# A change to a kernel

A Trainium2 kernel in raw Bass. Each change is traced through the code before it is run; then its result is given, and at the end why.

## The inputs

The reference program's inputs, by name, type and shape:

~~~text
x: float32 [4, 256, 256]
fside_BxSxS_0: float32 [4, 256, 256]
cond_512: float32 [4, 64]
L0_cond_w: float32 [256]
L0_cond_u: float32 [256]
L0_attn_w_qkv: float32 [256, 8192]
L0_attn_w_z: float32 [256, 4096]
L0_attn_w_b: float32 [256, 32]
L0_attn_w_a: float32 [256, 32]
L0_attn_conv_w: float32 [8192, 4]
L0_attn_dt_bias: float32 [32]
L0_attn_a_log: float32 [32]
L0_attn_norm_w: float32 [128]
L0_attn_w_out: float32 [4096, 256]
L0_cond2_w: float32 [256]
L0_cond2_u: float32 [256]
L0_ffn_gate_w: float32 [64, 256]
L0_ffn_gate_bias: float32 [64]
L0_ffn_w1: float32 [64, 64, 256]
L0_ffn_w2: float32 [64, 256, 64]
L0_ffn_shared_up: float32 [256, 256]
L0_ffn_shared_down: float32 [256, 256]
L1_cond_w: float32 [256]
L1_cond_u: float32 [256]
L1_attn_W_in: float32 [1024, 256]
L1_attn_conv_w: float32 [512, 512]
L1_attn_W_x: float32 [160, 512]
L1_attn_W_dt: float32 [512, 128]
L1_attn_b_dt: float32 [512]
L1_attn_D: float32 [512]
L1_attn_W_out: float32 [256, 512]
L1_cond2_w: float32 [256]
L1_cond2_u: float32 [256]
L1_ffn_w_router: float32 [256, 8]
L1_ffn_w_fc: float32 [8, 256, 256]
L1_ffn_w_proj: float32 [8, 256, 256]
~~~

## The kernel

This version passes the check below. Parts that the changes do not touch are left out, as marked.

~~~python
from contextlib import ExitStack
import concourse.bass as bass
from concourse import mybir
ALU = mybir.AluOpType
ACT = mybir.ActivationFunctionType
F32 = mybir.dt.float32
BF16 = mybir.dt.bfloat16
AX_X = mybir.AxisListType.X
ds = bass.ds
P = 128
B, T, C = 4, 256, 256
CT = C // P
NT = B * T
TT = NT // P
HALF = 512
NH = NT // HALF
NGATES = 4
NKH, NVH, HD = 16, 32, 128
GK, GV = 2, 4
NG = NKH // GK
NF = 2 * GK + GV
KS = 4
PAIRS = GV * B
SB = 32
# ... lines 25 to 28 left out
class Chain:
    def __init__(self, eng, sem, base=0):
        self.eng, self.sem, self.base, self.n = eng, sem, base, 0
    def __call__(self, ins):
        self.need(self.issue(ins))
    def issue(self, ins):
        self.n += 1
        ins.then_inc(self.sem, 1)
        return self.n
    def need(self, n):
        self.eng.wait_ge(self.sem, self.base + n)
def halves(h):
    return slice(h * HALF, (h + 1) * HALF)
def by_seq(ap, nb=B):
    return ap.rearrange("p (b t) -> p b t", b=nb)
def front_phase(nc, ctx, a, env, keep):
    xT, rT, ident, ones, cols = env["xT"], env["rT"], env["ident"], env["ones"], env["cols"]
    gate_dram, sem = env["gate_dram"], env["sem"]
# ... lines 47 to 66 left out
    banks = env["banks"]
# ... lines 68 to 75 left out
    decay_in = sem("decay_in")
    ba_full, beta_read, e_ready, l_ready, ga_ready = (
        sem(n) for n in ("ba_full", "beta_read", "e_ready", "l_ready", "ga_ready"))
    mag_ready, g3_ready, cols_full, rows_full = (
        sem(n) for n in ("mag_ready", "g3_ready", "cols_full", "rows_full"))
# ... lines 81 to 87 left out
    def decay_tensor(pe):
        pe.wait_ge(decay_in, 96)
        ba = banks[0][:].rearrange("p (t n) -> p t n", t=TT)
        for tt in range(TT):
            for c in range(CT):
                last = pe.matmul(ba[:, tt, :], rT[:, c, tt * P:(tt + 1) * P], wba[:, c, :],
# ... lines 94 to 145 left out
    side_in, gate_out, gate_ready = (sem(n) for n in ("side_in", "gate_out", "gate_ready"))
    tsum_ready, fm_ready, uk_ready, own_ready, own_used, den_ready, ln_ready, rec_ready = (
        sem(n) for n in ("tsum_ready", "fm_ready", "uk_ready", "own_ready", "own_used", "den_ready", "ln_ready",
                         "rec_ready"))
    tf_ready, dw_ready, ew_ready, ek_ready, euk_ready, r_ready = (
        sem(n) for n in ("tf_ready", "dw_ready", "ew_ready", "ek_ready", "euk_ready", "r_ready"))
    dve_step, pool_step = sem("front_dve_step"), sem("front_pool_step")
# ... lines 153 to 206 left out
    def vector(dve):
# ... lines 208 to 220 left out
        def scans(k):
            i, c = k // CT, k % CT
            for b in range(B):
                s = slice(b * T, (b + 1) * T)
                dec = decay[:, i, c, b:b + 1].to_broadcast([P, T])
                for to, of, way in ((num[:, k % 2, :], ekv, 1), (den[:, k % 2, :], ek, 1), (nb, ekv, -1), (db, ek, -1)):
                    last = dve.tensor_tensor_scan(to[:, s][:, ::way], dec, of[:, c, s][:, ::way],
# ... lines 228 to 237 left out
        def finish(k):
# ... lines 239 to 243 left out
            for b in range(B):
                s = slice(b * T, (b + 1) * T)
# ... lines 246 to 254 left out
        dve.tensor_tensor(rT[:], sig[:], gate[:, 0, :, :], ALU.mult).then_inc(r_ready, 1)
        early, middle, late = decay_vector(dve, step)
        scans(2)
        early()
        combine(2)
        middle()
        scans(3)
        finish(2)
        combine(3)
        late()
        finish(3)
        dve.sem_inc(gate_ready, 1)
    def tensor(pe):
        pe.wait_ge(consts_in, 16)
        pe.wait_ge(r_ready, 1)
        decay_tensor(pe)
    return dict(sync=sync, tensor=tensor, scalar=scalar, vector=vector, gpsimd=gpsimd)
# ... lines 272 to 281 stand in the diff
    beta, neg_g, rows, eye3, mask, identb = (
        keep[k] for k in ("beta", "neg_g", "rows", "eye3", "mask", "identb"))
    ident = env["ident"]
    def sb(name, shape, dt=F32):
        return ctx.enter_context(nc.sbuf_tensor(name, shape, dt))
    wf = sb("wf", [P, CT, NF, P])
    wz = sb("wz", [P, CT, GV, P])
    wo = sb("wo", [P, GV, C])
    taps_all, taps = sb("taps_all", [P, NG, NF, KS]), sb("taps", [P, NF, KS])
    norm_w = sb("norm_w", [P, 1])
    conv = sb("conv", [P, HF, HALF])
    feat = sb("feat", [P, 2 * GK, NT])
    sel = sb("sel", [96, GV, P], BF16)
    gcol, bcol, ccol = (sb(n, [P, GV, TT]) for n in ("gcol", "bcol", "ccol"))
    sq, rs = sb("sq", [P, 3, HALF]), sb("rs", [P, 3, HALF])
    qsq = sb("qsq", [P, GK, NT])
    lk, u2, iu = (sb(n, [P, GK, TT]) for n in ("ln_k2", "u2", "inv_u"))
    z = sb("z", [P, GV, TT, HD])
    m = sb("m", [P, PAIRS, 6 * P])
    by_tile = m[:].rearrange("p n (t x) -> p n t x", t=2)
    tmp = sb("tmp", [P, SB * SB])
    dec = [t[:, r * 3 * P:(r + 1) * 3 * P] for t in (tmp[:], qsq[:].rearrange("p k x -> p (k x)")) for r in range(2)]
    ksq = tmp[:].rearrange("p (h x) -> p h x", h=NH)
    blocks = sq[:].rearrange("p n x -> p (n x)")[:, 0:SB * SB].rearrange("p (n i) -> p n i", n=PAIRS * 2)
    invT, invU = blocks, tmp[:].rearrange("p (n c) -> p n c", n=PAIRS * 2)
    mt = sb("mt", [P, SB, SB])
    xp = mt[:].rearrange("p (v k) c -> p v k c", v=GV)
    inv = rs[:].rearrange("p n x -> p (n x)")[:, 0:SB * SB].rearrange("p (i c) -> p i c", i=SB)
    t64 = sb("t64", [P, PAIRS * 2, 2 * SB])
    pT = sb("pT", [P, PAIRS * 2, P])
    zs = sb("zs", [P, GV, NT])
    wf_in, wz_in, wo_in, small_in = (sem(n) for n in ("wf_in", "wz_in", "wo_in", "small_in"))
    proj_full, turn_full, gram_full, decay_full, gate_full, stage_full, cross_full, mix_full, rms_full, knorm_full, \
        out_full = (sem(n + "_full") for n in (
            "proj", "turn", "gram", "decay", "gate", "stage", "cross", "mix", "rms", "knorm", "out"))
    conv0_ready, feat_ready, qsq_ready, ksq_ready, lk_done, u_ready, dec_ready, zs_ready, z_ready, evicted, sq_ready, \
        ln_done, rs_ready = (sem(n) for n in (
            "conv0_ready", "feat_ready", "qsq_ready", "ksq_ready", "lk_done", "u_ready", "dec_ready", "zs_ready",
            "z_ready", "evicted", "sq_ready", "ln_done", "rs_ready"))
    taps_ready, tapped, conv_ready, sel_ready, heads_done, m_ready, mt_ready, inv_step, tr_ready, crossed, og_ready, \
        out_added = (sem(n) for n in (
            "taps_ready", "tapped", "conv_ready", "sel_ready", "heads_done", "m_ready", "mt_ready", "inv_step",
# ... lines 324 to 329 stand in the diff
    def m_diag(v, k):
        return by_tile[:, v * B + k // 2, k % 2, 2 * P:3 * P]
    def groups(eng, group):
        group(0, True, False)
        with eng.Fori(1, NG - 1) as g:
            group(g, False, False)
        group(NG - 1, False, True)
    def sync(sp):
        def load_features(p):
            sp.dma_start(wf[:], a["wf"][ds(p, 1), :, :, :, :].rearrange("o p c f n -> (o p) c f n")).then_inc(wf_in, 16)
        sp.dma_start(taps_all[:], a["taps"]).then_inc(small_in, 16)
        sp.dma_start(norm_w[:], a["norm_w"].rearrange("(p o) -> p o", o=1)).then_inc(small_in, 16)
        load_features(0)
        def group(g, first, last):
            sp.wait_ge(sel_ready, g + 1)
            sp.dma_start(wz[:], a["wz"][ds(g, 1), :, :, :, :].rearrange("o p c f n -> (o p) c f n")).then_inc(wz_in, 16)
# ... lines 346 to 368 stand in the diff
            for tt in range(TT):
                last = pe.matmul(banks[6 + kh][:, tt:tt + 1], ksq[:, tt // 4, tt % 4 * P:(tt % 4 + 1) * P],
                                 ones[:, 0:1], start=True, stop=True)
            last.then_inc(knorm_full, 1)
        def rms(g, n):
            pe.wait_ge(sum_ready, g * NU + n + 1)
            pe.matmul(banks[6 + n % 2][:], ones[:], sq[:, n % 3, :], start=True, stop=True).then_inc(rms_full, 1)
        def output(g, u, b, v):
            c, h = u // NH, u % NH
            if v == 0:
                pe.wait_ge(wo_in, (g + 1) * 16)
            pe.wait_ge(gated, g * NU + NH * v + h + 1)
            ins = pe.matmul(banks[b][:], wo[:, v, c * P:(c + 1) * P], zs[:, v, halves(h)],
                            start=(v == 0), stop=(v == GV - 1))
            if v == GV - 1:
                ins.then_inc(out_full, 1)
        def gram(g, n):
            kh, s = n // B, n % B
            b0, b1 = (2, 3) if n % 2 == 0 else (0, 1)
            qk = feat[:, 2 * kh:2 * kh + 2, :]
            t0, t1 = s * T, s * T + P
            pe.matmul(banks[b0][:], feat[:, 2 * kh + 1, t0:t1], qk[:, :, t0:t0 + T], start=True, stop=True)
            pe.matmul(banks[b1][:, 0:2 * P], feat[:, 2 * kh + 1, t1:t1 + P], qk[:, :, t1:t1 + P],
                      start=True, stop=True).then_inc(gram_full, 1)
        def decay(g, n):
            kh, s = n // B, n % B
            t0, t1 = s * T, s * T + P
            for r in range(2):
# ... lines 397 to 400 left out
                pe.matmul(e[:, 0:T], sel[:, 2 * kh + r, :], rows[:, t0:t0 + T], start=True, stop=False,
                          skip_group_check=True)
                pe.matmul(e[:, T:T + P], sel[:, 2 * kh + r, :], rows[:, t1:t1 + P], start=False, stop=False,
# ... lines 404 to 407 left out
        def turn_v(g, n):
            pe.wait_ge(feat_ready, g * NF * NH + HF + n + 1)
# ... lines 410 to 413 left out
        def gate(g, n):
            v, h = n // NH, n % NH
            for c in range(CT):
                last = pe.matmul(banks[n % 4][:], wz[:, c, v, :], rT[:, c, halves(h)],
                                 start=(c == 0), stop=(c == CT - 1))
            last.then_inc(gate_full, 1)
        def below32(v):
            for k in range(TT):
                for q in (0, 64):
                    last = pe.matmul(banks[2 + v][q + SB:q + 2 * SB, k * SB:(k + 1) * SB],
                                     m_diag(v, k)[q:q + SB, q + SB:q + 2 * SB], invU[q:q + SB, v * TT + k, :],
                                     start=True, stop=True, skip_group_check=True)
            last.then_inc(stage_full, 1)
        def merge32(v):
            for k in range(TT):
                n, at = v * TT + k, slice(k * SB, (k + 1) * SB)
                for q in (0, 64):
                    r = slice(q + SB, q + 2 * SB)
                    last = pe.matmul(banks[2 + v][q:q + SB, at], xp[r, v, k, :], invT[r, n, :], start=True, stop=True,
                                     skip_group_check=True)
                last = pe.matmul(banks[2 + v][SB:2 * SB, at], invT[SB:2 * SB, n, :], xp[SB:2 * SB, v, k, :],
                                 start=True, stop=True, skip_group_check=True)
            last.then_inc(stage_full, 1)
        lo, hi = slice(0, 64), slice(64, 128)
        def below64(v, k):
            return pe.matmul(banks[2 + v][hi, k * 64:(k + 1) * 64], m_diag(v, k)[lo, hi], t64[lo, v * TT + k, :],
                             start=True, stop=True, skip_group_check=True)
        def merge64(v, k):
            return pe.matmul(banks[2 + v][lo, k * 64:(k + 1) * 64], t64[hi, v * TT + k, :], pT[hi, v * TT + k, hi],
                             start=True, stop=True, skip_group_check=True)
        def solve(v, t):
            for s in range(B):
                last = pe.matmul(banks[2 + v][:, s * HD:(s + 1) * HD], pT[:, v * TT + 2 * s + t, :],
                                 z[:, v, 2 * s + t, :], start=True, stop=True)
            last.then_inc(stage_full, 1)
# ... lines 449 to 463 left out
        def group(g, first, last_group):
            p = g + 1
            before = g * NU
            EV = g * EVICTS
            pe.wait_ge(feat_ready, g * NF * NH + HF)
            if not first:
                pe.wait_ge(og_ready, before - 2)
            gram(g, 0)
            pe.wait_ge(conv_ready, (g + 1) * NF * NH)
            gram(g, 1)
            pe.wait_ge(sel_ready, g + 1)
            if first:
# ... lines 476 to 480 left out
            for n in range(1, GK * B):
# ... lines 482 to 485 left out
                if not first:
# ... lines 487 to 491 left out
            if not first:
                output(g - 1, 1, 5, 3)
                for u in (2, 3):
                    pe.wait_ge(dec_ready, g * PAIRS + 13 + u)
                    for v in range(GV):
                        output(g - 1, u, 4 + u, v)
            pe.wait_ge(wz_in, (g + 1) * 16)
            for n in range(NU):
                if n == 0:
                    pe.wait_ge(m_ready, (g + 1) * PAIRS)
                if n >= 4:
                    pe.wait_ge(zs_ready, g * NU + n - 3)
                gate(g, n)
            for n in range(NU):
                if n < 2:
                    pe.wait_ge(zs_ready, g * NU + n + 7)
                elif n < 4:
                    if not first:
                        pe.wait_ge(out_added, g * 4 + n - 5)
                else:
# ... lines 512 to 584 stand in the diff
                        pe.wait_ge(ln_done, g * NU + n - 3)
                    elif not last_group:
                        pe.wait_ge(lk_done, p * GK + n - 1)
                    else:
                        pe.wait_ge(out_added, g * 4 + n - 3)
                    rms(g, n - 2)
            for n in (NU - 2, NU - 1):
                pe.wait_ge(ln_done, g * NU + n - 1)
                rms(g, n)
        pe.wait_ge(env["consts_in"], 16)
        pe.wait_ge(env["consts_set"], 3)
        for n in range(HF):
            project_qk(0, n)
# ... lines 598 to 604 stand in the diff
            if u < 2:
                pe.wait_ge(og_ready, NG * NU - 1 + u)
            else:
                pe.wait_ge(ln_done, NG * NU - 3 + u)
            for v in range(GV):
# ... lines 610 to 616 stand in the diff
            act.activation(conv[:, n % HF, :], banks[b][:], ACT.Copy,
                           scale=taps[:, n // NH, KS - 1:KS]).then_inc(conv0_ready, 1)
        def silu(p, n):
            out = feat[:, n // NH, halves(n % NH)] if n < HF else conv[:, n - HF, :]
            act.wait_ge(conv_ready, p * NF * NH + n + 1)
            act.activation(out, conv[:, n % HF, :], ACT.Silu).then_inc(feat_ready, 1)
        def square_k(p, kh):
            act.wait_ge(feat_ready, p * NF * NH + 4 * kh + 4)
            for h in range(NH):
                act.activation(ksq[:, h, :], feat[:, 2 * kh + 1, halves(h)], ACT.Square).then_inc(ksq_ready, 1)
        def root_k(p, kh):
            act.wait_ge(knorm_full, p * GK + kh + 1)
            act.activation(lk[:, kh, :], banks[6 + kh][:, 0:TT], ACT.Ln, bias=EPS).then_inc(lk_done, 1)
            act.wait_ge(lk_done, p * GK + kh + 1)
            act.activation(u2[:, kh, :], lk[:, kh, :], ACT.Exp, scale=-1.0)
            act.activation(iu[:, kh, :], lk[:, kh, :], ACT.Exp, scale=0.5).then_inc(u_ready, 1)
        def square_q(g, first):
            if not first:
                act.wait_ge(sum_ready, g * NU)
            for kh in range(GK):
                for h in range(NH):
                    act.activation(qsq[:, kh, halves(h)], feat[:, 2 * kh, halves(h)], ACT.Square,
                                   scale=KQ ** 0.5).then_inc(qsq_ready, 1)
        def decays(g, first, n):
# ... lines 641 to 649 left out
        def take_blocks(g, kh, seqs, after):
            act.wait_ge(m_ready, g * PAIRS + after)
            t0, t1 = 2 * seqs[0], 2 * seqs[-1] + 2
            for q in range(4):
                r = slice(q * SB, (q + 1) * SB)
                to = blocks[r, :, :].rearrange("p (v t) i -> p v t i", v=GV)
                of = by_tile[r, :, :, 2 * P + q * SB:2 * P + (q + 1) * SB].rearrange("p (v s) t i -> p v (s t) i", v=GV)
                act.activation(to[:, 2 * kh:2 * kh + 2, t0:t1, :], of[:, 2 * kh:2 * kh + 2, t0:t1, :],
                               ACT.Copy).then_inc(blocks_ready, 1)
        def root(g, first, n):
            if n >= 3:
                act.wait_ge(gated, g * NU + n - 2)
            elif not first:
                act.wait_ge(gated, g * NU)
            act.wait_ge(rms_full, g * NU + n + 1)
            act.activation(rs[:, n % 3, :], banks[6 + n % 2][:], ACT.Ln, scale=1.0 / HD, bias=EPSQ).then_inc(ln_done, 1)
            act.wait_ge(ln_done, g * NU + n + 1)
            act.activation(rs[:, n % 3, :], rs[:, n % 3, :], ACT.Exp, scale=-0.5).then_inc(rs_ready, 1)
        def take_v(g, n):
            v, h = n // NH, n % NH
            act.wait_ge(turn_full, g * NU + n + 1)
            for t in range(4):
                tt = 4 * h + t
                last = act.activation(z[:, v, tt, :], banks[2 + n % 4][:, t * P:(t + 1) * P], ACT.Copy,
                                      scale=iu[:, v // 2, tt:tt + 1])
# ... lines 675 to 681 stand in the diff
            def take_silu(n):
                if not last_group:
                    silu(p, n)
            act.wait_ge(sel_ready, g + 1)
            for n in range(GK * B):
                decays(g, first, n)
                if n == 5:
                    take_blocks(g, 0, range(0, 4), 8)
            take_blocks(g, 1, range(0, 2), 12)
            take_blocks(g, 1, range(2, 4), 16)
            for n in range(HF, NF * NH):
                silu(g, n)
            square_q(g, first)
            for n in range(NU):
                act.wait_ge(gate_full, g * NU + n + 1)
                act.activation(zs[:, n // NH, halves(n % NH)], banks[n % 4][:], ACT.Silu).then_inc(zs_ready, 1)
            act.wait_ge(u_ready, (g + 1) * GK)
            for n in range(NU):
# ... lines 700 to 751 stand in the diff
                if not last_group:
                    if n == 2:
                        root_k(p, 0)
                        square_k(p, 1)
                    if n == 3:
                        root_k(p, 1)
                take_tap(HF + n)
                if n < 2:
                    take_silu(6 + n)
                if n == 0 and not last_group:
                    square_k(p, 0)
                if n == 1:
                    act.preload_act_table_set("natural_log_exp_and_others")
                if n >= 2:
                    root(g, first, n - 2)
            root(g, first, NU - 2)
            root(g, first, NU - 1)
        act.wait_ge(small_in, 32)
        act.wait_ge(taps_ready, 1)
        for n in range(HF):
            own_tap(0, n)
            if n >= 1:
                silu(0, n - 1)
        for n in range(NU):
            own_tap(0, HF + n)
            if n == 0:
                silu(0, HF - 1)
        act.preload_act_table_set("natural_log_exp_and_others")
        for kh in range(GK):
            square_k(0, kh)
            root_k(0, kh)
        groups(act, group)
    def vector(dve):
        def take_taps(p):
            if not isinstance(p, int) or p > 0:
# ... lines 787 to 793 stand in the diff
            dve.wait_ge(conv0_ready, p * NF * NH + n + 1)
            for k in range(1, KS):
                if k > 1:
                    dve.wait_ge(tapped, (p * NF * NH + n) * 2 + k - 1)
                dve.scalar_tensor_tensor(acc[:, :, k:], src[:, :, 0:T - k], taps[:, n // NH, KS - 1 - k:KS - k],
                                         acc[:, :, k:], ALU.mult, ALU.add).then_inc(
                                             tapped if k < KS - 1 else conv_ready, 1)
        def add_output(g, u, b):
            c, h = u // NH, u % NH
            dve.wait_ge(out_full, g * 4 + u + 1)
            dve.tensor_tensor(xT[:, c, halves(h)], xT[:, c, halves(h)], banks[b][:], ALU.add).then_inc(out_added, 1)
        def take_heads(p):
            hs = ds(p * GV, GV)
            dve.tensor_copy(gcol[:], neg_g[:, :, hs].rearrange("p t h -> p h t"))
            dve.tensor_copy(bcol[:], beta[:, :, hs].rearrange("p t h -> p h t")).then_inc(heads_done, 1)
            dve.tensor_copy(sel[:], eye3[:, hs].unsqueeze(2).to_broadcast([96, GV, P])).then_inc(sel_ready, 1)
# ... lines 810 to 819 left out
        def group(g, first, last_group):
            p = g + 1
            if not last_group:
                take_taps(p)
            dve.wait_ge(heads_done, g * 2 + 2)
            if not first:
                normalize(g - 1, 6)
                normalize(g - 1, 7)
            for n in range(GK * B):
                kh, s = n // B, n % B
                b0, b1 = (2, 3) if n % 2 == 0 else (0, 1)
                dve.wait_ge(gram_full, g * GK * B + n + 1)
                for r in range(2):
                    v, d = 2 * kh + r, dec[(2 * n + r) % 4]
                    dve.wait_ge(dec_ready, g * PAIRS + 2 * n + r + 1)
                    to = m[:, v * B + s, :]
                    dve.scalar_tensor_tensor(to[:, 0:2 * T].rearrange("p (a i) -> p a i", a=2),
                                             banks[b0][:].rearrange("p (a i) -> p a i", a=2),
                                             ccol[:, v, 2 * s:2 * s + 1],
                                             d[:, 0:T].unsqueeze(1).to_broadcast([P, 2, T]), ALU.mult, ALU.mult)
                    dve.scalar_tensor_tensor(to[:, 2 * T:].rearrange("p (a i) -> p a i", a=2),
                                             banks[b1][:, 0:T].rearrange("p (a i) -> p a i", a=2),
                                             ccol[:, v, 2 * s + 1:2 * s + 2],
                                             d[:, T:].unsqueeze(1).to_broadcast([P, 2, P]), ALU.mult, ALU.mult)\
# ... lines 844 to 852 stand in the diff
            for j in range(SB - 1):
                n = SB - 1 - j
                t = tmp[:, 0:n * (j + 1)].rearrange("p (i c) -> p i c", i=n)
                below = inv[:, j + 1:, 0:j + 1]
                if j > 0:
# ... lines 858 to 865 stand in the diff
                if not last_group:
# ... lines 867 to 881 stand in the diff
                fill(HF + n)
                if n >= 2:
                    normalize(g, n - 2)
            if not last_group:
                scale_heads(p)
        dve.wait_ge(small_in, 32)
        take_taps(0)
        for n in range(NF * NH):
            convolve(0, n)
        take_heads(0)
        scale_heads(0)
        groups(dve, group)
        for n in (6, 7):
            normalize(NG - 1, n)
        for u, b in enumerate((4, 5, 6, 7)):
            add_output(NG - 1, u, b)
    def gpsimd(pool):
        pool.memset(t64[:], 0.0).then_inc(zeroed, 1)
        pool.memset(pT[:], 0.0).then_inc(zeroed, 1)
        def add(g, n):
            pool.wait_ge(sq_ready, g * NU + n + 1)
            out = sq[:, n % 3, :]
            pool.tensor_tensor(out, out, qsq[:, n // 4, halves(n % NH)], ALU.add).then_inc(sum_ready, 1)
        def multiply(g, n):
            out = zs[:, n // NH, halves(n % NH)]
            pool.wait_ge(og_ready, g * NU + n + 1)
            pool.tensor_tensor(out, out, rs[:, n % 3, :], ALU.mult).then_inc(gated, 1)
        def group(g, first):
            if not first:
                pool.wait_ge(gated, g * NU)
                pool.wait_ge(tr_ready, g * TURNS)
                pool.sem_inc(pool_passed, 1)
            pool.memset(inv, 0.0).then_inc(inv_zero, 1)
# ... lines 915 to 922 stand in the diff
                pool.tensor_copy(pT[r, :, r], invT[r, :, :]).then_inc(placed, 1)
            pool.wait_ge(qsq_ready, (g + 1) * 4)
            for n in range(NU):
                add(g, n)
                if n >= 2:
                    multiply(g, n - 2)
            for n in (NU - 2, NU - 1):
                multiply(g, n)
        group(0, True)
        with pool.Fori(1, NG) as g:
            group(g, False)
    return dict(sync=sync, tensor=tensor, scalar=scalar, vector=vector, gpsimd=gpsimd)
def late_gates(nc, ctx, a, env, named):
    def sb(n, shape, dt=F32):
# ... lines 937 to 945 left out
    f = sb("slice", [P, T])
# ... lines 947 to 983 left out
    def part(dve, k, u):
        step = Chain(dve, step_done, BEFORE_SLICES + k * SLICE_STEPS)
        step.n = (0, 2, 2, 4, 5, 6, 10, 11)[u]
        if u == 0:
# ... lines 988 to 993 left out
            dve.sem_inc(ex_ready, 1)
# ... lines 995 to 998 left out
        elif u in (3, 4):
            to_num, to_den, way = ((nf, df, 1), (nb, db, -1))[u - 3]
            for g in range(G):
                dec = now[:, g:g + 1].to_broadcast([P, T])
                for to, of in ((to_num, ekv[:]), (to_den, ex[:, 0, :])):
                    last = dve.tensor_tensor_scan(to[:, g, ::way], dec, of[:, ::way], 0.0, ALU.mult, ALU.add)
# ... lines 1005 to 1019 left out
def moe_phase(nc, ctx, a, env, which):
    sem, banks, xT, rT, ones, ident = (env[k] for k in ("sem", "banks", "xT", "rT", "ones", "ident"))
    name = f"ffn{which}_"
    E, TOP = ((64, 6), (8, 2))[which]
# ... lines 1024 to 1029 left out
    def named(n):
        return sem(name + n)
# ... lines 1032 to 1034 left out
    LOGITS = 3
    UNWEIGHTED = 2 * NS
    chunk = sb("chunk", [P, 2, 4, 2 * P])
    EA = E if 3 * E <= P else 40
    KA, KB = 3 * EA, 3 * (E - EA)
# ... lines 1040 to 1050 left out
    w3_of = [(slice(0, EA), w3[:, :, 0:KA].rearrange("p t (n e) -> p t n e", n=3))]
    if KB:
        w3_of.append((slice(EA, E), w3[:, :, KA:].rearrange("p t (n e) -> p t n e", n=3)))
# ... lines 1054 to 1065 left out
    w_ready, wT_full, wT_ready, wTb_ready, dve_step, spread_ready, pool_passed = (
        named(n) for n in ("w_ready", "wT_full", "wT_ready", "wTb_ready", "dve_step", "spread_ready", "pool_passed"))
# ... lines 1068 to 1072 left out
    def sync(sp):
        if which == 0:
            for h in range(NH):
                sp.dma_start(gate[:, :, halves(h)], env["gate_dram"][:, :, halves(h)]).then_inc(gate_in[h], 16)
# ... lines 1077 to 1079 left out
        def load(c, slot, low=False):
# ... lines 1081 to 1085 left out
            else:
                of, n = (rows[EA:E, :], E - EA) if low else (rows[0:EA, :], EA)
                for i in range(3):
                    sp.dma_start(spread[i * n:(i + 1) * n, slot, :], of).then_inc(chunk_in[slot], 16)
# ... lines 1090 to 1108 left out
    def gpsimd(pool):
# ... lines 1110 to 1115 left out
        def cast(k, j):
            slot = (FIRST + j) % 2
            pool.wait_ge(chunk_in[slot], k * ARRIVED + ((FIRST + j) // 2 + 1) * ARRIVED)
            pool.sem_inc(pool_passed, 1)
# ... lines 1120 to 1131 left out
    def scalar(act):
# ... lines 1133 to 1135 left out
        for h in range(NH):
            act.activation(sig[:, :, halves(h)], xT[:, :, halves(h)], ACT.Sigmoid).then_inc(sig_ready, 1)
        act.wait_ge(logits_full, 1)
        src = banks[LOGITS][:, 0:TT * E].rearrange("p (t e) -> p t e", t=TT)
        if which == 0:
            act.activation(sc[:], src, ACT.Sigmoid).then_inc(scores_ready, 1)
# ... lines 1142 to 1146 left out
        if KB:
# ... lines 1148 to 1150 left out
            act.activation(wTb[:, 0:HALF], banks[0][0:KB, :], ACT.Copy)
            act.activation(wTb[:, HALF:], banks[1][0:KB, :], ACT.Copy).then_inc(wTb_ready, 1)
        if late:
            late["scalar"](act)
        before = 2 if KB else 0
# ... lines 1156 to 1163 left out
    def vector(dve):
        step = Chain(dve, dve_step)
        for h in range(NH):
# ... lines 1167 to 1169 left out
            dve.tensor_tensor(rT[:, :, halves(h)], sig[:, :, halves(h)], gate[:, :, halves(h)],
# ... lines 1171 to 1229 left out
        for of, to in w3_of:
            dve.tensor_tensor(to[:, :, 2, :], rest[:, :, of], part[:, 1, :, of], ALU.subtract)
            dve.tensor_copy(to[:, :, 0, :], part[:, 0, :, of])
            dve.tensor_copy(to[:, :, 1, :], part[:, 1, :, of]).then_inc(w_ready, 1)
# ... lines 1234 to 1249 left out
        for c in range(CT):
            for h in range(NH):
                dve.tensor_tensor(xT[:, c, halves(h)], xT[:, c, halves(h)], banks[4 + 2 * c + h][:], ALU.add)
    def tensor(pe):
        def hidden(n, u, slot):
# ... lines 1255 to 1257 left out
            for c in range(CT):
                last = pe.matmul(banks[h][:], chunk[:, slot, c, t * P:(t + 1) * P], rT[:, c, halves(h)],
                                 start=(c == 0), stop=(c == CT - 1))
            last.then_inc(hidden_full, 1)
        def weights(n, u, slot, low=False):
# ... lines 1263 to 1265 left out
            at = slice(t * P, (t + 1) * P)
            rows, of = (KB, wTb) if low else (KA, wTa)
            pe.matmul(banks[2 + h][:], spreadb[0:rows, slot, at], of[:, halves(h)], start=True, stop=True)\
# ... lines 1269 to 1289 left out
        for tt in range(TT):
            pe.wait_ge(r_ready, tt // (TT // NH) + 1)
            for c in range(CT):
                last = pe.matmul(banks[LOGITS][:, tt * E:(tt + 1) * E], rT[:, c, tt * P:(tt + 1) * P], rw[:, c, :],
# ... lines 1294 to 1309 left out
        for tt in range(TT):
            h, at = tt // 4, slice(tt % 4 * P, (tt % 4 + 1) * P)
            if KB:
                pe.transpose(banks[h][0:KB, at], w3[:, tt, KA:], ident[:])
            last = pe.transpose(banks[2 + h][0:KA, at], w3[:, tt, 0:KA], ident[:])
# ... lines 1315 to 1346 left out
def mixer_phase(nc, ctx, a, env):
    sem, banks, xT, rT = (env[k] for k in ("sem", "banks", "xT", "rT"))
# ... lines 1349 to 1355 left out
    win_in, wconv_in, wout_in, sig_ready, r_ready = (
        sem("mixer_" + n) for n in ("win_in", "wconv_in", "wout_in", "sig_ready", "r_ready"))
    unit_full, silu_done, dve_done = (sem("mixer_" + n) for n in ("unit_full", "silu_done", "dve_done"))
    NU = NI * NH
# ... lines 1360 to 1364 left out
    def tensor(pe):
        def unit(n, w, x, kt, m):
            h = n % NH
            for c in range(kt):
                last = pe.matmul(banks[n % 8][:], w[:, c, m * P:(m + 1) * P], x[:, c, halves(h)],
# ... lines 1370 to 1372 left out
        for n in range(NU):
            pe.wait_ge(r_ready, n % NH + 1)
            unit(n, win, rT, CT, n // NH)
        for n in range(NU, 2 * NU):
            pe.wait_ge(dve_done, n - 7)
            unit(n, win, rT, CT, n // NH)
# ... lines 1379 to 1386 left out
    def scalar(act):
        for h in range(NH):
            act.activation(sig[:, :, halves(h)], xT[:, :, halves(h)], ACT.Sigmoid).then_inc(sig_ready, 1)
        for n in range(NU):
            act.wait_ge(unit_full, NU + n + 1)
            act.activation(zs[:, n // NH, halves(n % NH)], banks[n % 8][:], ACT.Silu).then_inc(silu_done, 1)
    def vector(dve):
        for h in range(NH):
            dve.wait_ge(sig_ready, h + 1)
            dve.tensor_tensor(rT[:, :, halves(h)], sig[:, :, halves(h)], gate[:, :, halves(h)],
                              ALU.mult).then_inc(r_ready, 1)
        for n in range(NU):
            dve.wait_ge(unit_full, n + 1)
            dve.tensor_copy(xs[:, n // NH, halves(n % NH)], banks[n % 8][:]).then_inc(dve_done, 1)
        dve.wait_ge(wout_in, 32)
        dve.wait_ge(silu_done, NU)
        for n in range(NU):
            dve.wait_ge(unit_full, 2 * NU + n + 1)
            m = n // NH
            dve.scalar_tensor_tensor(y[:, m, halves(n % NH)], banks[n % 8][:], D[:, m:m + 1],
                                     zs[:, m, halves(n % NH)], ALU.mult, ALU.mult).then_inc(dve_done, 1)
        for n in range(CT * NH):
            dve.wait_ge(unit_full, 3 * NU + n + 1)
            out = xT[:, n // NH, halves(n % NH)]
# ... lines 1411 to 1414 left out
def layers_kernel(nc, a, out):
    with ExitStack() as ctx:
        def sem(name):
            return ctx.enter_context(nc.semaphore(name))
        def sb(name, shape, dt=F32):
            return ctx.enter_context(nc.sbuf_tensor(name, shape, dt))
        env = dict(sem=sem)
        env["banks"] = [ctx.enter_context(nc.psum_tensor(f"bank{i}", [P, 512], F32)) for i in range(8)]
        env["xT"], env["rT"] = sb("xT", [P, CT, NT]), sb("rT", [P, CT, NT])
        env["ident"], env["ones"], env["cols"] = sb("ident", [P, P]), sb("ones", [P, P]), sb("cols", [P, 2])
        env["gate_dram"] = nc.dram_tensor("gate_dram", (P, CT, NT), F32).ap()
        env["consts_in"], env["consts_set"] = sem("consts_in"), sem("consts_set")
        phase_end, out_done = sem("phase_end"), sem("out_done")
# ... lines 1428 to 1466 left out
def laid_out(inputs):
# ... lines 1468 to 1470 left out
    def packed(w, first, per):
        w = w.reshape(CT, P, -1, HD)
        return np.stack([np.stack([w[:, :, first(g, j)] for j in range(per)], 2) for g in range(NG)])\
            .transpose(0, 2, 1, 3, 4)
    def feature(g, j):
        if j < 2 * GK:
            return (j % 2) * NKH + g * GK + j // 2
        return 2 * NKH + g * GV + j - 2 * GK
    def chunks(w1, w2):
        first = w1.reshape(CT, P, -1, 2 * P).transpose(2, 1, 0, 3)
        return np.concatenate([first, w2.reshape(-1, 2, P, C).transpose(0, 2, 1, 3)], 2)
    def spread(experts, width, n, parts, first=0):
        owner = np.arange(n * 2 * P) // width - first
# ... lines 1484 to 1487 left out
    d = {
# ... lines 1489 to 1493 left out
        "wf": packed(arr("L0_attn_w_qkv"), feature, NF),
        "wz": packed(arr("L0_attn_w_z"), lambda g, j: g * GV + j, GV),
        "wo": arr("L0_attn_w_out").reshape(NG, GV, HD, C).transpose(0, 2, 1, 3),
        "taps": np.stack([np.stack([arr("L0_attn_conv_w").reshape(-1, HD, KS)[feature(g, j)] for j in range(NF)])
# ... lines 1498 to 1503 left out
        "L0_spread": spread(64, 64, 17, 2, first=4),
# ... lines 1505 to 1528 left out
~~~

## The check

Each version is built for the chip and then run in the instruction-level simulator with its race detector on. The run must end, and the outputs must be finite and agree with the reference within bounds. A version can fail by a data race, a semaphore race, a deadlock, NaN or inf, wrong values, a read of memory that it has not written, or a refusal by the build. The simulator fills memory that was never written with NaN and refuses most reads of bytes that still belong to an earlier tile. The race detector takes semaphore waits and drains, with what follows from them, as order. Queue order serves between TensorE's matmuls and transposes, except in the row-tile case below; on another engine it does not order a compute instruction's write after an earlier compute instruction's read, whatever the distance. It also counts as data races, when nothing orders them, two engines on one PSUM bank and 32-partition quadrant, reads included; two matmuls from different row tiles of one tiling mode into one bank and quadrant; and two Pool instructions in which different Q7 cores both read or both write the same 16 partitions, the cores being counted from each operand's start partition. A wait on an engine's compute instruction covers its earlier compute instructions. Most reads of SBUF or PSUM bytes last written under another tensor's name are refused, padding included.

## Change 1, to the kernel above

~~~diff
--- before.py
+++ after.py
@@ -272,10 +272,10 @@
 HF = 2 * GK * NH
 NU = GV * NH
 KQ = HD * HD * 1e-6
-EVICTS = 24
+EVICTS = 20
+STAGES = 16
 TURNS = 2
 BLOCKS = 12
-Y_AT, X_AT = [1, 2, 4, 6], [3, 5, 7, 8]
 def delta_phase(nc, ctx, a, env, keep):
     sem, banks, xT, rT, ones, cols = (env[k] for k in ("sem", "banks", "xT", "rT", "ones", "cols"))
     EPS, EPSQ = cols[:, 0:1], cols[:, 1:2]
@@ -324,6 +324,7 @@
             "tr_ready", "crossed", "og_ready", "out_added"))
     zeroed, inv_zero, inv_set, sum_ready, gated = (
         sem(n) for n in ("zeroed", "inv_zero", "inv_set", "sum_ready", "gated"))
+    y_full, x_full, q_ready, x_ready = (sem(n) for n in ("y_full", "x_full", "q_ready", "x_ready"))
     blocks_ready, t64_set, placed = sem("blocks_ready"), sem("t64_set"), sem("placed")
     pe_passed, pool_passed = sem("pe_passed"), sem("pool_passed")
     INV_STEPS = 2 * (SB - 1)
@@ -346,23 +347,26 @@
             if not last:
                 sp.wait_ge(conv0_ready, (g + 1) * NF * NH)
                 load_features(g + 1)
-            sp.wait_ge(tr_ready, g * TURNS + 1)
+            sp.wait_ge(tr_ready, g * TURNS + 2)
             sp.dma_start(wo[:], a["wo"][ds(g, 1), :, :, :].rearrange("o p v n -> (o p) v n")).then_inc(wo_in, 16)
         groups(sp, group)
     def tensor(pe):
+        def half(p, n, c):
+            b = [0, 1, 6, 7][n % 4] if n < HF else n % 2
+            pe.wait_ge(wf_in, (p + 1) * 16)
+            ins = pe.matmul(banks[b][:], wf[:, c, n // NH, :], rT[:, c, halves(n % NH)],
+                            start=(c == 0), stop=(c == CT - 1))
+            if c == CT - 1:
+                ins.then_inc(proj_full, 1)
         def project(p, n):
-            b = [6, 7, 0, 1][n % 4] if n < HF else n % 2
-            pe.wait_ge(wf_in, (p + 1) * 16)
             for c in range(CT):
-                last = pe.matmul(banks[b][:], wf[:, c, n // NH, :], rT[:, c, halves(n % NH)],
-                                 start=(c == 0), stop=(c == CT - 1))
-            last.then_inc(proj_full, 1)
+                half(p, n, c)
         def project_qk(p, n):
             if n >= 4:
                 pe.wait_ge(conv_ready, p * NF * NH + n - 3)
             project(p, n)
         def project_v(p, n):
-            pe.wait_ge(conv_ready, p * NF * NH + n + 7)
+            pe.wait_ge(conv_ready, p * NF * NH + (n + 5 if n < 2 else n + 7))
             project(p, HF + n)
         def k_norm(p, kh):
             pe.wait_ge(ksq_ready, p * 4 + 2 * kh + 2)
@@ -512,73 +516,79 @@
                     pe.wait_ge(z_ready, g * NU + n - 3)
                 turn_v(g, n)
             if not last_group:
-                for n in range(4):
-                    if n >= 2:
-                        pe.wait_ge(zs_ready, g * NU + n + 3)
+                for n in range(2):
+                    pe.wait_ge(zs_ready, g * NU + n + 5)
+                    project_qk(p, n)
+            def filler(n, c):
+                if last_group:
+                    return
+                if c == 0:
+                    if n >= 4:
+                        pe.wait_ge(conv_ready, p * NF * NH + n - 3)
                     elif first:
                         pe.wait_ge(dec_ready, PAIRS)
                     else:
-                        pe.wait_ge(out_added, g * 4 + n - 1)
-                    project_qk(p, n)
-            def filler(n):
-                if not last_group:
-                    project_qk(p, n)
+                        pe.wait_ge(out_added, g * 4 + n - 3)
+                half(p, n, c)
             pe.wait_ge(tr_ready, g * TURNS + 1)
             for v in range(GV):
                 pe.wait_ge(z_ready, g * NU + 4 + v + 1)
                 pe.sem_inc(pe_passed, 1)
                 below32(v)
+                if v % 2:
+                    filler(2, v // 2)
             pe.wait_ge(tr_ready, g * TURNS + 2)
             for v in range(GV):
                 pe.wait_ge(evicted, EV + v + 1)
                 pe.sem_inc(pe_passed, 1)
                 merge32(v)
-            filler(4)
+                filler(3 + v // 2, v % 2)
             pe.wait_ge(t64_set, (g + 1) * 2)
             pe.wait_ge(placed, g * 4 + 2)
             for y, x in ((0, None), (1, None), (2, 0), (3, 1), (None, 2), (None, 3)):
                 if y is not None:
                     pe.wait_ge(evicted, EV + 4 + y + 1)
+                    pe.wait_ge(q_ready, g * GV + y + 1)
                 if x is not None:
-                    pe.wait_ge(evicted, EV + 8 + Y_AT[x])
+                    pe.wait_ge(evicted, EV + 8 + x + 1)
                 pe.sem_inc(pe_passed, 1)
                 if x is not None:
                     for k in range(TT):
                         last_x = merge64(x, k)
                         if y is not None:
                             last_y = below64(y, k)
-                    last_x.then_inc(stage_full, 1)
+                    last_x.then_inc(x_full, 1)
                 else:
                     for k in range(TT):
                         last_y = below64(y, k)
                 if y is not None:
-                    last_y.then_inc(stage_full, 1)
-            filler(5)
+                    last_y.then_inc(y_full, 1)
+                    filler(5 + y // 2, y % 2)
             pe.wait_ge(placed, g * 4 + 4)
             for v in range(GV):
-                pe.wait_ge(evicted, EV + 8 + X_AT[v])
+                pe.wait_ge(x_ready, g * GV + v + 1)
                 solve(v, 0)
             for v in range(GV):
-                pe.wait_ge(evicted, EV + 16 + v + 1)
+                pe.wait_ge(evicted, EV + 12 + v + 1)
                 cross(v)
-            filler(6)
+            for c in range(CT):
+                filler(7, c)
             for v in range(GV):
                 pe.wait_ge(crossed, g * GV + v + 1)
                 solve(v, 1)
-            filler(7)
             for n in range(NU):
                 if n < 4:
-                    pe.wait_ge(evicted, EV + 20 + n + 1)
+                    pe.wait_ge(evicted, EV + 16 + n + 1)
                 else:
                     pe.wait_ge(og_ready, g * NU + n - 3)
                 mix(g, n)
                 if not last_group:
                     if n == 3:
-                        pe.wait_ge(conv_ready, p * NF * NH + 6)
+                        pe.wait_ge(conv_ready, p * NF * NH + 8)
                         k_norm(p, 1)
                     project_v(p, n)
                     if n == 1:
-                        pe.wait_ge(conv_ready, p * NF * NH + 5)
+                        pe.wait_ge(conv_ready, p * NF * NH + 7)
                         k_norm(p, 0)
                 if n >= 2:
                     if n >= 4:
@@ -598,7 +608,7 @@
         for n in range(NU):
             project_v(0, n)
         for kh in range(GK):
-            pe.wait_ge(conv_ready, 5 + kh)
+            pe.wait_ge(conv_ready, 7 + kh)
             k_norm(0, kh)
         groups(pe, group)
         for u, b in enumerate((4, 5, 6, 7)):
@@ -610,7 +620,7 @@
                 output(NG - 1, u, b, v)
     def scalar(act):
         def own_tap(p, n):
-            b = [6, 7, 0, 1][n % 4] if n < HF else n % 2
+            b = [0, 1, 6, 7][n % 4] if n < HF else n % 2
             if n >= HF:
                 act.wait_ge(feat_ready, p * NF * NH + n - HF + 1)
             act.wait_ge(proj_full, p * NF * NH + n + 1)
@@ -675,7 +685,6 @@
             last.then_inc(z_ready, 1)
         def group(g, first, last_group):
             p = g + 1
-            full = g * EVICTS
             def take_tap(n):
                 if not last_group:
                     own_tap(p, n)
@@ -700,52 +709,54 @@
                 take_v(g, n)
             if not last_group:
                 act.wait_ge(taps_ready, p + 1)
-            for n in range(4):
+            for n in range(2):
                 take_tap(n)
-            act.wait_ge(zeroed, 2)
-            act.wait_ge(tr_ready, g * TURNS + 1)
-            for q in range(2):
-                r = slice(q * SB, (q + 1) * SB)
-                act.activation(t64[r, :, r], invU[r, :, :], ACT.Copy).then_inc(t64_set, 1)
-            for v in range(GV):
+            full = g * STAGES
+            def negated(v):
                 act.wait_ge(stage_full, full + v + 1)
-                src = banks[2 + v][:, 0:TT * SB].rearrange("p (k c) -> p k c", k=TT)
-                act.mul(xp[:, v, :, :], src, -1.0).then_inc(evicted, 1)
-            for v in range(GV):
+                act.mul(xp[:, v, :, :], banks[2 + v][:, 0:TT * SB].rearrange("p (k c) -> p k c", k=TT), -1.0)\
+                   .then_inc(evicted, 1)
+            def merged32(v):
                 act.wait_ge(stage_full, full + 4 + v + 1)
                 src = banks[2 + v][:, 0:TT * SB].rearrange("p (k c) -> p k c", k=TT)
                 of = slice(v * TT, (v + 1) * TT)
-                act.activation(pT[0:SB, of, SB:2 * SB], src[0:SB], ACT.Copy)
                 act.activation(t64[SB:2 * SB, of, 0:SB], src[SB:2 * SB], ACT.Copy)
-                act.activation(pT[64:64 + SB, of, 64 + SB:P], src[64:64 + SB], ACT.Copy).then_inc(evicted, 1)
+                act.activation(pT[0:SB, of, SB:2 * SB], src[0:SB], ACT.Copy).then_inc(evicted, 1)
+            def negated64(v):
+                act.wait_ge(y_full, g * GV + v + 1)
+                act.mul(t64[64:P, v * TT:(v + 1) * TT, :], banks[2 + v][64:P, :].rearrange("p (k c) -> p k c", k=TT),
+                        -1.0).then_inc(evicted, 1)
+            act.wait_ge(zeroed, 2)
+            for v in range(GV):
+                negated(v)
+            take_tap(2)
+            merged32(0)
+            merged32(1)
+            take_tap(3)
+            merged32(2)
+            take_silu(0)
+            merged32(3)
             take_tap(4)
-            take_silu(0)
-            at = full + 8
-            for what, v in (("y", 0), ("y", 1), ("x", 0), ("y", 2), ("x", 1), ("y", 3), ("x", 2), ("x", 3)):
-                at += 1
-                act.wait_ge(stage_full, at)
-                src = banks[2 + v][:].rearrange("p (k c) -> p k c", k=TT)
-                of = slice(v * TT, (v + 1) * TT)
-                if what == "y":
-                    act.mul(t64[64:P, of, :], src[64:P], -1.0).then_inc(evicted, 1)
-                else:
-                    act.activation(pT[0:64, of, 64:P], src[0:64], ACT.Copy).then_inc(evicted, 1)
+            negated64(0)
+            take_silu(1)
+            negated64(1)
             take_tap(5)
-            take_silu(1)
+            negated64(2)
             take_silu(2)
+            negated64(3)
+            take_tap(6)
+            take_silu(3)
             for v in range(GV):
-                act.wait_ge(stage_full, full + 16 + v + 1)
+                act.wait_ge(stage_full, full + 8 + v + 1)
                 act.activation(z[:, v, 0::2, :], banks[2 + v][:].rearrange("p (s d) -> p s d", s=B),
                                ACT.Copy).then_inc(evicted, 1)
-            take_silu(3)
-            take_tap(6)
             take_silu(4)
+            take_tap(7)
+            take_silu(5)
             for v in range(GV):
-                act.wait_ge(stage_full, full + 20 + v + 1)
+                act.wait_ge(stage_full, full + 12 + v + 1)
                 act.activation(z[:, v, 1::2, :], banks[2 + v][:].rearrange("p (s d) -> p s d", s=B),
                                ACT.Copy).then_inc(evicted, 1)
-            take_tap(7)
-            take_silu(5)
             for n in range(NU):
                 act.wait_ge(mix_full, g * NU + n + 1)
                 act.activation(sq[:, n % 3, :], banks[2 + n % 4][:], ACT.Square).then_inc(sq_ready, 1)
@@ -787,7 +798,7 @@
                 dve.wait_ge(conv_ready, p * NF * NH)
             dve.tensor_copy(taps[:], taps_all[:, ds(p, 1), :, :].rearrange("p o f k -> p (o f) k")).then_inc(taps_ready, 1)
         def convolve(p, n):
-            b = [6, 7, 0, 1][n % 4] if n < HF else n % 2
+            b = [0, 1, 6, 7][n % 4] if n < HF else n % 2
             acc, src = by_seq(conv[:, n % HF, :], 2), by_seq(banks[b][:], 2)
             if n == 0:
                 dve.wait_ge(taps_ready, p + 1)
@@ -844,9 +855,9 @@
                        .then_inc(m_ready, 1)
             if not first:
                 add_output(g - 1, 0, 4)
+                add_output(g - 1, 1, 5)
             dve.wait_ge(blocks_ready, (g + 1) * BLOCKS)
             dve.transpose(mt[:].rearrange("p j i -> p i j"), blocks.rearrange("p n i -> p i n")).then_inc(mt_ready, 1)
-            adds = {} if first else {0: (1, 5), 6: (2, 6), 12: (3, 7)}
             dve.wait_ge(inv_set, g + 1)
             dve.wait_ge(mt_ready, g + 1)
             done = g * INV_STEPS
@@ -858,8 +869,6 @@
                     dve.wait_ge(inv_step, done + 2 * j)
                 dve.tensor_tensor(t, mt[:, j, j + 1:].unsqueeze(2).to_broadcast([P, n, j + 1]),
                                   inv[:, j, 0:j + 1].unsqueeze(1).to_broadcast([P, n, j + 1]), ALU.mult).then_inc(inv_step, 1)
-                if j in adds:
-                    add_output(g - 1, *adds[j])
                 dve.wait_ge(inv_step, done + 2 * j + 1)
                 dve.tensor_tensor(below, below, t, ALU.subtract).then_inc(inv_step, 1)
             def fill(n):
@@ -867,15 +876,41 @@
                     convolve(p, n)
             dve.wait_ge(inv_step, done + INV_STEPS)
             dve.transpose(invU.rearrange("p n c -> p c n"), inv.rearrange("p i c -> p c i")).then_inc(tr_ready, 1)
+            if not first:
+                add_output(g - 1, 2, 6)
+                add_output(g - 1, 3, 7)
             dve.transpose(invT.rearrange("p n i -> p i n"), inv).then_inc(tr_ready, 1)
-            for n in range(5):
-                fill(n)
+            def fill(n):
+                if not last_group:
+                    convolve(p, n)
+            def last_block(v):
+                dve.wait_ge(stage_full, g * STAGES + 4 + v + 1)
+                src = banks[2 + v][64:64 + SB, 0:TT * SB].rearrange("p (k c) -> p k c", k=TT)
+                dve.tensor_copy(pT[64:64 + SB, v * TT:(v + 1) * TT, 64 + SB:P], src).then_inc(q_ready, 1)
+            def merged64(v):
+                dve.wait_ge(x_full, g * GV + v + 1)
+                dve.tensor_copy(pT[0:64, v * TT:(v + 1) * TT, 64:P],
+                                banks[2 + v][0:64, :].rearrange("p (k c) -> p k c", k=TT)).then_inc(x_ready, 1)
+            dve.wait_ge(zeroed, 2)
+            fill(0)
+            last_block(0)
+            last_block(1)
+            fill(1)
+            last_block(2)
+            last_block(3)
+            fill(2)
+            fill(3)
+            merged64(0)
+            fill(4)
+            for v in (1, 2, 3):
+                merged64(v)
+            fill(5)
+            fill(6)
             for v in range(GV):
                 dve.wait_ge(cross_full, g * GV + v + 1)
                 dve.tensor_tensor(z[:, v, 1::2, :], z[:, v, 1::2, :], banks[2 + v][:].rearrange("p (s d) -> p s d", s=B),
                                   ALU.subtract).then_inc(crossed, 1)
-            for n in range(5, HF):
-                fill(n)
+            fill(7)
             for n in range(NU):
                 if n == 1 and not last_group:
                     take_heads(p)
@@ -915,8 +950,13 @@
             pool.wait_ge(inv_zero, g + 1)
             pool.sem_inc(pool_passed, 1)
             pool.memset(inv.rearrange("p i c -> p (i c)")[:, ::SB + 1], 1.0).then_inc(inv_set, 1)
+            pool.wait_ge(tr_ready, g * TURNS + 1)
+            pool.wait_ge(zeroed, 2)
+            pool.sem_inc(pool_passed, 1)
+            for q in range(2):
+                r = slice(q * SB, (q + 1) * SB)
+                pool.tensor_copy(t64[r, :, r], invU[r, :, :]).then_inc(t64_set, 1)
             pool.wait_ge(tr_ready, (g + 1) * TURNS)
-            pool.wait_ge(zeroed, 2)
             pool.sem_inc(pool_passed, 1)
             for q in (2, 3, 0, 1):
                 r = slice(q * SB, (q + 1) * SB)
~~~

### Trace

1. Hunks in order.
- Constants: `EVICTS` 24 to 20, new `STAGES = 16`; `Y_AT` and `X_AT` removed.
- Four new semaphores: `y_full`, `x_full`, `q_ready`, `x_ready`.
- sync: the `wo` load waits for `g * TURNS + 2`.
- `half` replaces the body of `project`; q/k projection banks become 0, 1, 6, 7. `project_v` and `k_norm` thresholds change.
- PE group: two projections after `turn_v`, then half-projection fillers among the solve stages; new waits.
- scalar: `t64` diagonal copies removed, new order of taps and evictions, banks 2 to 5.
- vector: `add_output` calls moved, `last_block` and `merged64` write `pT`.
- gpsimd: `tensor_copy` into `t64`, with `t64_set`.

2. Projection banks. The three bank tables agree in `half`, `own_tap` and `convolve`. Slots are n=0:0, 1:1, 2:6, 3:7, 4:0, 5:1, 6:6, 7:7. Reuse at n waits `conv_ready` +n-3, which is convolution n-4, the same bank. `project_v(p,0)` needs bank 0 after convolution 4 (+5) and n=1 after convolution 5 (+6): `n + 5 if n < 2`. At n=2 the wait is +9, convolution 8. `k_norm` on banks 6 and 7 needs +7 and +8; both places have them. Closed.

3. Who held these banks earlier in the group? Gates 4 and 5 used banks 0 and 1; the waits are `zs_ready` +5 and +6. Banks 6 and 7 held decays and outputs 2 and 3. Output u raises `out_added` to (g-1)*4+u+1, so u=2 gives 4g-1 and u=3 gives 4g; the filler wait `g * 4 + n - 3` gives 4g-1 at n=2 and 4g at n=3. In the first group `dec_ready` at PAIRS covers the decays. Closed.

4. Filler coverage: (2,0) and (2,1) after v=1 and 3; (3,0),(3,1),(4,0),(4,1) in merge32; (5,0),(5,1),(6,0),(6,1) after y=0..3; (7,0),(7,1). With n=0,1 in front, `proj_full` climbs in order to 8. Accumulation pairs have other matmuls between them, but those go to banks 2 to 5, and the flag clearing is per bank and quadrant (the Trainium skill, PSUM page). Sums survive.

5. Counts. `stage_full` per group: below32 4, merge32 4, two solves 8, total 16 = STAGES. `evicted`: negated 1-4, merged32 5-8, negated64 9-12, z 13-16 and 17-20 = EVICTS. PE waits: merge32 EV+v+1; below64 EV+4+y+1; merge64 EV+8+x+1; cross EV+12+v+1; mix EV+16+n+1. All match. For g=1 the bases are 20 and 16, and `y_full` and `x_full` start at 4. Each counter has one incrementing engine.

6. Can the order lock up, middle group?
- PE reaches below32(0..3) on tr+1. Filler 2 needs u=2 added: DVE does that right after the first transpose, with output 2 already issued by PE before the gates.
- ACT: taps 0, 1, negated 0-3, tap 2 (projection 3), merged32(0), (1), tap 3 (projection 4, finished after merge32(1)). merged32(2) needs stage 7, which needs only EV+3.
- Filler(4,0) needs convolution 0; DVE `fill(0)` follows the transposes and needs only tap 0.
- DVE last_block(0),(1) need stages 5, 6; fill(1) then releases filler(5,0). last_block(2),(3) need 7, 8; below64(0) needs EV+5 and q 1.
- ACT then merged32(3), tap 4, negated64(0), silu 1 (convolution 1), negated64(1), tap 5 (projection 6, after below64(1)).
- PE (2,0) needs EV+7, q 3, EV+9; filler(6,0) needs convolution 2, which needs tap 2 only. PE (3,1) needs EV+10; then EV+11, and EV+12 behind silu 2 (convolution 2). None needs anything later.
- DVE fill(3), merged64(0), fill(4) with tap 4, merged64(1..3), fill(5), fill(6) with tap 6 (projection 7, before (None, 2)). ACT silu 3 needs fill(3).
- solve(v,0), cross, filler 7 on convolution 3, tap 7, silu 5 on fill(5), crossed, solve(v,1), mix. No cycle. In the last group fillers, taps and fills vanish together, and what is left is a chain.

7. Is `add_output(g-1,1,5)` before the inversion too early? PE issues `output(g - 1, 1, 5, 3)` straight after the gram loop, before any wait on the inversion. `turn_v` n=2,3 wait 4g-3 and 4g-2, the u=0 and u=1 adds. Closed.

8. `wo` overwrite: outputs 2 and 3 of g-1 must have read it. Their adds stand before the second transpose, so tr+2 covers them. tr+1 would not have; the diff moved the wait.

9. PSUM sharing of banks 2 to 5. After merge32(v), ACT reads quadrants 0 and 1, DVE `last_block` reads quadrant 2. The skill's PSUM page says different quadrants of a bank run clean. below64(y) writes quadrants 2, 3 after `q_ready` y+1; merge64(x) writes quadrants 0, 1, whose ACT readers ended with EV+4+x+1. DVE `merged64` then reads the low half, ACT read the high half earlier. solve(v,0) writes the whole bank after `x_ready` v+1, with all of EV+9..12 already waited for. Row tiles 0 and 64 in the interleaved pass go to banks 2+y and 2+x, which differ in every pair. Closed.

10. `pT` contents for solve: diagonals from Pool (`placed` +4), [0:32, 32:64] ACT (EV+5..8), [64:96, 96:128] DVE (`q_ready`), [0:64, 64:128] DVE (`x_ready`). merge64 reads `pT[hi, ..., hi]`: Pool places q=2,3 first and +2 is waited, q part waited at y=x. The zero memset precedes each writer through `zeroed`. Earlier-group reads by PE precede the `stage_full` that DVE waits for.

11. `t64` on Pool. It copies `invU[r]` after tr+1, written by the DVE transpose; `zeroed` orders it after the memset. The second copy starts at partition 32, so its core differs from the core that a full memset used on those partitions; the memset of `t64` is closed by `zeroed`, and that of `inv` by tr+1, because DVE waited on `inv_set`. The pT copies use the same start partitions per quadrant, so the same cores. The later `add` waits `sq_ready`, which lies behind PE's waits on `t64_set` and `placed`. No PSUM operand. PE reads of `t64` in g-1 precede gram g, which DVE waited for before tr. ACT writes columns 0:32 of rows 32:64 and, in `negated64`, rows 64:128, other bytes.

12. `tmp` reuse: `square_k(p,0)` writes `ksq` in mix n=0; Pool's read of `invU` ended before PE's `t64_set` wait, and mix_full follows. `xp` (the `mt` bytes): ACT lost its own tr wait, but `stage_full` comes from below32, behind tr+1, itself after the last inversion step. Closed. silu 3 now precedes the first z eviction and writes `feat`; cross, mix and the solve readers matter. solve reads `pT` and `z`. The bodies of `cross` and `mix` are left out; silu 0 to 5 came before mix in the old order too, and this change alters only whether silu 3 and later precede cross. That cannot be settled on printed lines beyond noting the left-out operands.

13. Space and names: no new SBUF. Four more semaphores against the 256 on the core, of which some are reserved; the total is not formable from the printed lines. The redefinition of `fill` is identical. Operand starts are 0, 32 and 64, with matching shapes (8 by 32 and 8 by 64).

14. Forecast: nothing found fails. The riskiest new access is DVE's `pT` and PSUM read in `last_block` beside ACT on the same bank, closed by the disjoint quadrants and by `pe.wait_ge(q_ready, g * GV + y + 1)`. What remains open is the left-out bodies and the semaphore total. A pass is expected.

Verdict before the run: it passes the check (chance of passing: 85 in 100).

### Result

The version passed the check. It also gave the right result on a Trainium2 chip.

## Why change 1 passed

A near version failed with a data race:

~~~text
RaceCondition: Single-core race (core 0)
WRITE(wo) without proper synchronization with prior op READ(wo) which is PE instruction #661, but this WRITE is only synchronized with PE instructions through #656. The current op is SDMA packets on HWDGE queue of SP (qSPDynamicHW) engines 0,1,2,3,4,5,6,7,8,9,10,11,12,13,14,15 (#20 on engine 0).
Prior Instruction I-1288 :  PE Matmult wait:S[gated]>=R[PE_tmp_1221] out=[dt.float32@bank7_set:[[512, 128], [1, 512]]] in=[dt.float32@zs_set+512:[[4096, 128], [1, 512]], dt.float32@wo_set+128:[[1024, 128], [1, 128]]] start_tensor_calc=True stop_tensor_calc=False tile_size=(128, 128) tile_position=(0, 0) 
[cut]
~~~

From that version to this one:

~~~diff
--- before.py
+++ after.py
@@ -348,5 +348,5 @@
                 sp.wait_ge(conv0_ready, (g + 1) * NF * NH)
                 load_features(g + 1)
-            sp.wait_ge(tr_ready, g * TURNS + 1)
+            sp.wait_ge(tr_ready, g * TURNS + 2)
             sp.dma_start(wo[:], a["wo"][ds(g, 1), :, :, :].rearrange("o p v n -> (o p) v n")).then_inc(wo_in, 16)
         groups(sp, group)
~~~

The place that could break most easily is the single-buffered `wo`. In a group after the first, PE still multiplies with the previous group's `wo` in `output(g - 1, u, 4 + u, v)` for u=2 and 3. The change moves the adds that consume those results: `add_output(g - 1, 2, 6)` and `add_output(g - 1, 3, 7)` now stand between the two DVE transposes that raise `tr_ready`. Each add waits on `out_full`, which the v=3 matmul raises, so it covers PE's earlier reads of `wo`. Only the second increment, `g * TURNS + 2`, follows those adds; the first follows only the adds for u=0 and 1. `sp.wait_ge(tr_ready, g * TURNS + 2)` therefore orders the load after every read.

The near version waited for `g * TURNS + 1`. Its message names the SP queue's write of `wo` against PE instruction #661, a matmul into `bank7_set` reading `wo_set+128`, with order reaching only #656. Bank 7 is u=3, whose column block is c=1, which fits the offset of 128 and `output(g - 1, 3, 7, v)` with v=0. The message shows the rule: a DMA write needs semaphore order after an earlier read by another engine's instruction. In the passing kernel the add for u=3 stood inside the inversion loop at j=12, before either transpose, so `+ 1` was enough there.

The trace in hindsight. The forecast was right. Step 8 decided it: it names the u=2 and u=3 adds before the second transpose and says "tr+1 would not have", exactly the near version's fault. Step 6's order closes as written, and step 5's counts of 16 and 20 recount correctly. Step 12 says "silu 0 to 5 came before mix in the old order too", which is true. Step 12 left `cross` and `mix` open on left-out bodies, and step 13 left the semaphore total open; the result settles both for the checker, and the correct chip output supports it without proving every ordering. Step 11's same-core claim for `pT` holds against the new `t64` copies, which start at partitions 0 and 32 as the `pT` copies of those quadrants do. It would not hold against the `pT` memset, which starts at partition 0, but `pool.wait_ge(zeroed, 2)` orders that one.

To carry over. When a change moves consumers of a single-buffered operand across one of several increments of the semaphore that releases its reload, recount which increment now follows the last read, and check that the DMA waits for that one.
